# A change to a kernel

A Trainium2 kernel in raw Bass for eight cores. Each change is traced through the code before it is run; then its result is given, and at the end why.

## The inputs

From the reference program:

~~~python
kernel_name = 'mk_seq_postln_d1_jaxref_1024_fc5a3f'
def setup_inputs(seed: int = 0):
    np.random.seed(seed)
    _w = jnp.asarray
    def _L0_attn_setup():
        import jax, jax.numpy as jnp
        import numpy as np
        NUM_HEADS = 16
        key = jax.random.key(seed)
        ks = jax.random.split(key, 9)
        B, L, D = (8, 1024, 1024)
        H, dk, dv = (NUM_HEADS, 64, 64)
        s = 0.02
        return {'x': jax.random.normal(ks[0], (B, L, D), dtype=jnp.float32), 'Wq': jax.random.normal(ks[1], (D, H * dk), dtype=jnp.float32) * s, 'bq': jax.random.normal(ks[2], (H * dk,), dtype=jnp.float32) * s, 'Wk': jax.random.normal(ks[3], (D, H * dk), dtype=jnp.float32) * s, 'bk': jax.random.normal(ks[4], (H * dk,), dtype=jnp.float32) * s, 'Wv': jax.random.normal(ks[5], (D, H * dv), dtype=jnp.float32) * s, 'bv': jax.random.normal(ks[6], (H * dv,), dtype=jnp.float32) * s, 'Wo': jax.random.normal(ks[7], (H * dv, D), dtype=jnp.float32) * s, 'bo': jax.random.normal(ks[8], (D,), dtype=jnp.float32) * s}
    _L0_attn_in = _L0_attn_setup()
    def _L0_ffn_setup():
        import jax, jax.numpy as jnp
        import numpy as np
        EPS = 1e-05
        def _quantize(W):
            gamma = jnp.mean(jnp.abs(W))
            return jnp.clip(jnp.round(W / (gamma + EPS)), -1.0, 1.0)
        key = jax.random.key(seed)
        k_x, k_w1, k_b1, k_w2, k_b2 = jax.random.split(key, 5)
        n_embd = 1024
        d_ff = 4 * n_embd
        B, S = (4, 4096)
        bound1 = 1.0 / np.sqrt(n_embd)
        bound2 = 1.0 / np.sqrt(d_ff)
        x = jax.random.normal(k_x, (B, S, n_embd), dtype=jnp.float32)
        W1 = jax.random.uniform(k_w1, (d_ff, n_embd), jnp.float32, -bound1, bound1)
        b1 = jax.random.uniform(k_b1, (d_ff,), jnp.float32, -bound1, bound1)
        W2 = jax.random.uniform(k_w2, (n_embd, d_ff), jnp.float32, -bound2, bound2)
        b2 = jax.random.uniform(k_b2, (n_embd,), jnp.float32, -bound2, bound2)
        return {'x': x, 'W1': W1, 'b1': b1, 'W2': W2, 'b2': b2}
    _L0_ffn_in = _L0_ffn_setup()
    _d = {
        "L0_attn_x": _L0_attn_in["x"],
        "L0_attn_Wq": _L0_attn_in["Wq"],
        "L0_attn_bq": _L0_attn_in["bq"],
        "L0_attn_Wk": _L0_attn_in["Wk"],
        "L0_attn_bk": _L0_attn_in["bk"],
        "L0_attn_Wv": _L0_attn_in["Wv"],
        "L0_attn_bv": _L0_attn_in["bv"],
        "L0_attn_Wo": _L0_attn_in["Wo"],
        "L0_attn_bo": _L0_attn_in["bo"],
        "L0_ffn_W1": _L0_ffn_in["W1"],
        "L0_ffn_b1": _L0_ffn_in["b1"],
        "L0_ffn_W2": _L0_ffn_in["W2"],
        "L0_ffn_b2": _L0_ffn_in["b2"],
    }
    _x0 = _d["L0_attn_x"]
    _d["L0_attn_x"] = jax.random.normal(jax.random.fold_in(jax.random.key(seed), 1), (2, 8192, 1024), dtype=_x0.dtype)
    del _x0
    return _d
~~~

## The kernel

This version passes the check below. Parts that the changes do not touch are left out, as marked.

~~~python
import numpy as np
import concourse.bass as bass
import concourse.mybir as mybir
from concourse.bass_utils import run_bass_kernel_spmd
from contextlib import ExitStack
F32 = mybir.dt.float32
BF16 = mybir.dt.bfloat16
AF = mybir.ActivationFunctionType
ALU = mybir.AluOpType
AX = mybir.AxisListType
AP = bass.AP
NB = 4
NP = 16
STEPS = 32
QSTEPS = 64
PIECES = 2
BATCH = 4
HSTEPS = NP * STEPS
TOTAL = NB * HSTEPS
DRAIN = 3
# ... lines 21 to 27 stand in the diff
QN = 4096 * 1024
RECS = 2
NORMS = RECS + 3
# ... lines 31 to 46 stand in the diff
def value_step(p, g):
    if g < 6:
        r = (4, 4, 6, 6, 7, 7)[g]
    elif g == STEPS - 1:
        r = g + 2
    else:
        r = g + 3 if (g + 2) % BATCH == 1 else g + 2
    return STEPS * p + r
def sum_step(p, b):
    return STEPS * p + BATCH * b + BATCH + 1
assert all(value_step(0, g) < g + PTR for g in range(STEPS))
assert all(sum_step(0, g // BATCH) < g + PTR for g in range(STEPS))
VALUES = {}
for unit in range(NB * NP * STEPS):
    VALUES.setdefault(value_step(unit // STEPS, unit % STEPS), []).append((unit // STEPS, unit % STEPS))
SUMS = {sum_step(p, b): (p, b) for p in range(NB * NP) for b in range(STEPS // BATCH)}
def value_count(p, g):
    return STEPS * p + g + 1
def is_switch(group, k):
    return k % 8 == 4 if group[0] == "f2" else k == 8
def plan():
    at = {}
    for h in range(NB):
        need = sum(slots_of(g) for g in HEADS[h])
# ... lines 71 to 73 left out
        for g in HEADS[h]:
            G, n = GIDX[g], slots_of(g)
            if g == ("f1", h - 1, 0):
                free = max(free, s + LN_GAP)
            at[G] = []
            while len(at[G]) < n:
# ... lines 80 to 83 left out
                while s >= free and k < top and credit >= 1 and len(at[G]) < n:
                    if len(at[G]) == n - 1 and r in (1, 2, 3):
                        break
                    if k > 0 and is_switch(g, len(at[G])):
# ... lines 88 to 94 left out
        assert s <= HSTEPS * (h + 1) - 2, (h, s)
    return at
FILL_AT = plan()
FILL = [0] * (TOTAL + DRAIN)
for steps in FILL_AT.values():
    for one in steps:
        FILL[one] += 1
ENDS = {FILL_AT[G][-1]: G for G in range(NPRO, NATT)}
def bank(G):
    if G < NPRO:
        return G % 3, G - 3
    if G < NATT:
        return 0, (G - 1 if G > NPRO else 6)
    i = G - NATT
# ... lines 109 to 114 stand in the diff
                    or s % STEPS in (1, 2) or long and s % STEPS == 0)
    for p in range(NB * NP - 1):
        s = STEPS * (p + 1) + 4
        for k in range(NORMS):
            while not is_free(s, False):
                s += 1
            norm[s] = (p, k)
# ... lines 122 to 143 stand in the diff
CHUNK_INC = [chunk_inc(c) for c in range(48 * NB)]
STAGED = [g for g in PRO + ATT if g[0] == "q" or (g[0] in "kv" and g[1] >= 1)]
SIDX = {g: i for i, g in enumerate(STAGED)}
def staged_count(n, ring):
    return sum(32 if STAGED[k][0] == "q" else 16 for k in range(n + 1) if k % ring == n % ring)
SR = 3
KV_AT = 11
def build_nc():
    nc = bass.Bass("TRN2", target_bir_lowering=False)
    def dram(name, shape, dtype=F32, kind="ExternalInput"):
        return nc.dram_tensor(name, shape, dtype, kind=kind)
    xh = dram("x", [2048, 1024])
    xth = dram("xT", [NB, 128, 4096])
    wh = {k: dram(n, [128, 8192]) for k, n in (("q", "Wq"), ("k", "Wk"), ("v", "Wv"), ("o", "Wo"))}
    bqh, bkh, boh, b2h = (dram(n, [1024]) for n in ("bq", "bk", "bo", "b2"))
    bvh, b1h = dram("bv", [128, 8]), dram("b1", [128, 32])
    w1h, w2h = dram("W1", [16, 128, 2048]), dram("W2", [16, 128, 2048])
    yh = dram("y", [2048, 1024], kind="ExternalOutput")
    wq1h = dram("wq1", [16, 128, 2048], BF16, "Internal")
    wq2h = dram("wq2", [16, 128, 2048], BF16, "Internal")
# ... lines 164 to 170 stand in the diff
        nbytes = shape[-1] * (2 if dtype == BF16 else 4)
        off[0] = at + ((nbytes + 31) // 32) * 32
        assert off[0] <= 229344, f"sbuf overflow at {name}: {off[0]}"
        return nc.alloc_sbuf_tensor_at(name, shape, dtype, offset=at)
    K = alloc("K", [128, 4096], BF16)
    V = alloc("V", [128, 4096], BF16)
    ones = alloc("ones", [128, 32], BF16)
    Q = alloc("Q", [128, QR * 1024], BF16)
    PT = alloc("PT", [128, PTR * 1024], BF16)
    o_sb = alloc("o_sb", [128, 512], F32)
    u_sb = alloc("u_sb", [128, 256], F32)
    t_sb = alloc("t_sb", [128, 256], F32)
    rec = alloc("rec", [128, 256], F32)
    A2 = alloc("A2", [128, 4096], BF16)
    x1 = alloc("x1", [128, 4096], F32)
    bo_bc = alloc("bo_bc", [128, 1024], F32)
    b2_bc = alloc("b2_bc", [128, 1024], F32)
# ... lines 188 to 200 stand in the diff
    rstd = alloc("rstd", [128, 4], F32)
    vareps = alloc("vareps", [128, 1], F32)
    mhalf = alloc("mhalf", [128, 1], F32)
    warm = alloc("warm", [1, 16], F32)
    A0 = off[0]
    W = {"k": alloc("Wk_sb", [128, 8192], BF16), "v": alloc("Wv_sb", [128, 8192], BF16)}
    C0 = off[0]
    W["q"] = alloc("Wq_sb", [128, 8192], BF16)
    xT = [alloc(f"xT{i}", [128, 4096], BF16) for i in range(3)]
    bk_bc = alloc("bk_bc", [128, 1024], F32)
    bq_bc = alloc("bq_bc", [128, 1024], F32)
    off[0] = A0
    Wo = alloc("Wo_sb", [128, 8192], BF16)
    ring = [alloc(f"ring{i}", [128, 2048], BF16) for i in range(4)]
    assert off[0] == C0
    ring += [alloc(f"ring{i}", [128, 2048], BF16) for i in range(4, 6)]
    hT = alloc("hT", [128, 16384], BF16)
    x1T = alloc("x1T", [128, 4096], BF16)
    x1bf = [alloc(f"x1bf{i}", [128, 1024], BF16) for i in range(2)]
    with ExitStack() as es:
        E = es.enter_context
        psS = E(nc.psum_tensor("psS", [128, 2048], F32))
        psO = E(nc.psum_tensor("psO", [128, 1024], F32))
        psF = E(nc.psum_tensor("psF", [128, 1024], F32))
        def sem(name):
            return E(nc.semaphore(name))
        sW = {k: sem(f"sW{k}") for k in "kqvo"}
        sXT = [sem(f"sXT{i}") for i in range(3)]
        sBias, sBias2 = sem("sBias"), sem("sBias2")
        sStg = [sem(f"sStg{i}") for i in range(SR)]
        sQ = [sem(f"sQ{i}") for i in range(QR)]
        sK = [sem(f"sK{i}") for i in range(4)]
# ... lines 233 to 240 stand in the diff
        pS, pV, pF, pW, pX = sem("pS"), sem("pV"), sem("pF"), sem("pW"), sem("pX")
        pU = sem("pU")
        aExp = sem("aExp")
        vInit, vEv, vO, vRec, vMul = sem("vInit"), sem("vEv"), sem("vO"), sem("vRec"), sem("vMul")
        vHalf, vSwap, vSum = sem("vHalf"), sem("vSwap"), sem("vSum")
        vPrep, vGacc, vX1bf, vLn1, vY = sem("vPrep"), sem("vGacc"), sem("vX1bf"), sem("vLn1"), sem("vY")
        vMv, vOwn = sem("vMv"), sem("vOwn")
        gInit, gBo, gB2, gVar, gRstd = sem("gInit"), sem("gBo"), sem("gB2"), sem("gVar"), sem("gRstd")
        blk = E(nc.Block())
        def out_banks(G):
            i = bank(G)[0]
            if i == 0:
                return psF[:, 0:512], psF[:, 512:1024]
# ... lines 254 to 256 left out
        def _(e):
            def load_xt(h):
                e.dma_start(xT[h % 3][:, :], AP(xth, h * 524288, [[4096, 128], [1, 4096]])
                            ).then_inc(sXT[h % 3], 16)
            def load_w(k):
                e.dma_start(W[k][:, :], wh[k].ap()[:, :]).then_inc(sW[k], 16)
            e.memset(mhalf[:, :], -0.5).then_inc(gInit, 1)
            load_xt(0)
# ... lines 265 to 267 left out
            load_xt(1)
            load_xt(2)
            def load_x1(h, t):
                if h > 0:
                    e.wait_ge(sY[t], 16 * h)
                e.dma_start(x1[:, t * 1024:t * 1024 + 1024],
                            AP(xh, (h * 512 + t * 128) * 1024, [[1024, 128], [1, 1024]])).then_inc(sX1[t], 16)
            def add_bo(h, t):
                e.wait_ge(sX1[t], 16 * (h + 1))
                e.tensor_tensor(x1[:, t * 1024:t * 1024 + 1024], x1[:, t * 1024:t * 1024 + 1024],
                                bo_bc[:, :], ALU.add).then_inc(gBo, 1)
            def add_b2(h, t):
                e.wait_ge(vLn1, 4 * h + t + 1)
                e.tensor_tensor(x1[:, t * 1024:t * 1024 + 1024], x1[:, t * 1024:t * 1024 + 1024],
                                b2_bc[:, :], ALU.add).then_inc(gB2, 1)
            def inverse_std(t):
                inverse[0] += 1
                e.wait_ge(vMv, inverse[0])
                if inverse[0] > 1:
                    e.wait_ge(gRstd, inverse[0] - 1)
                e.tensor_scalar(vareps[:, :], mv[:, 2 * t + 1:2 * t + 2], LN_EPS, None, ALU.add).then_inc(gVar, 1)
                e.wait_ge(gVar, inverse[0])
                e.tensor_tensor(rstd[:, t:t + 1], vareps[:, :], mhalf[:, :], ALU.pow).then_inc(gRstd, 1)
            inverse = [0]
            e.wait_ge(gInit, 1)
            e.wait_ge(sBias2, 2 * 16)
            for s in range(TOTAL):
                if s in ENDS and GROUPS[ENDS[s]][0] == "o":
                    inverse_std(GROUPS[ENDS[s]][2])
                if s in ENDS and GROUPS[ENDS[s]][0] == "f2" and GROUPS[ENDS[s]][2] % 2 == 1:
                    inverse_std(GROUPS[ENDS[s]][2] - 1)
                    inverse_std(GROUPS[ENDS[s]][2])
                if s in ENDS:
# ... lines 301 to 310 stand in the diff
                            add_bo(0, t)
                    if kind == "o":
                        add_b2(h, i)
                    if kind == "f2" and i % 2 == 1:
                        load_x1(h + 1, i - 1)
# ... lines 316 to 324 stand in the diff
        def _(e):
            e.dma_start(bk_bc[:, :], AP(bkh, 0, [[0, 128], [1, 1024]])).then_inc(sBias, 16)
            e.dma_start(bq_bc[:, :], AP(bqh, 0, [[0, 128], [1, 1024]])).then_inc(sBias, 16)
            e.dma_start(bvc[:, :], bvh.ap()[:, :]).then_inc(sBias, 16)
            e.dma_start(b1c[:, :], b1h.ap()[:, :]).then_inc(sBias, 16)
            def store_stage(G):
                kind, h, m = GROUPS[G]
                e.wait_ge(vEv, 2 * G + 2)
                n = SIDX[kind, h, m]
                at = (n % SR) * 1024
                if kind == "v":
                    e.dma_start(AP(vsh, h * 524288 + m * 1024, [[4096, 128], [1, 1024]]),
                                stg[:, at:at + 1024]).then_inc(sStg[n % SR], 16)
                    return
                if kind == "k":
                    e.dma_start(AP(ksh, h * 524288 + m * 1024, [[4096, 128], [1, 1024]]),
                                stg[:, at:at + 1024]).then_inc(sStg[n % SR], 16)
                    return
                for par in range(2):
                    e.dma_start(AP(qsh, h * 524288 + (2 * m + par) * 1024, [[8192, 64], [1, 1024]]),
                                stg[64 * par:64 * par + 64, at:at + 1024]).then_inc(sStg[n % SR], 16)
            def load_q(p):
# ... lines 347 to 351 left out
                for par in range(2):
                    e.dma_start(Q[64 * par:64 * par + 64, (p % QR) * 1024:(p % QR) * 1024 + 1024],
                                AP(qsh, h * 524288 + j * 1024, [[8192, 64], [1, 1024]])).then_inc(sQ[p % QR], 16)
            def load_kv(h, m):
# ... lines 356 to 362 left out
                e.dma_start(K[:, m * 1024:m * 1024 + 1024],
                            AP(ksh, h * 524288 + m * 1024, [[4096, 128], [1, 1024]])).then_inc(sK[m], 16)
                e.wait_ge(pV, value_count(p, 8 * m + 7))
                e.dma_start(AP(V, m * 128, [[4096, 128], [512, 8], [1, 128]]),
                            AP(vsh, h * 524288 + m * 128, [[4096, 128], [512, 8], [1, 128]])).then_inc(sV[m], 16)
            def load_chunk(c):
                if c >= WR:
                    G, ends = chunk_group(c - WR)
                    if ends:
                        e.wait_ge(pF, G + 1)
                    else:
                        e.wait_ge(pW, CHUNK_INC[c - WR])
                else:
                    e.wait_ge(pF, GIDX["q", 3, 3] + 1)
                i = c % 48
                if i < 16:
                    e.dma_start(ring[c % WR][:, :], AP(wq1h, i * 262144, [[2048, 128], [1, 2048]])
                                ).then_inc(sRing[c % WR], 16)
                else:
                    e.dma_start(ring[c % WR][:, :], AP(wq2h, (i % 16) * 262144, [[2048, 128], [1, 2048]])
                                ).then_inc(sRing[c % WR], 16)
            def prep_load(i):
                if i >= CR:
                    e.wait_ge(vPrep, i - CR + 1)
                src = w1h if i % 64 < 32 else w2h
                e.dma_start(Wch[:, (i % CR) * 1024:(i % CR) * 1024 + 1024],
                            AP(src, (i % 32 // 2) * 262144 + (i % 2) * 1024, [[2048, 128], [1, 1024]])
                            ).then_inc(sWch[i % CR], 16)
            def prep_store(i):
# ... lines 392 to 403 stand in the diff
                                      x1bf[t % 2][:, :]).then_inc(sX1T[t % 2], 16)
            def store_y(h, t):
                e.wait_ge(vY, 4 * h + t + 1)
                e.dma_start(AP(yh, (h * 512 + t * 128) * 1024, [[1024, 128], [1, 1024]]),
                            x1[:, t * 1024:t * 1024 + 1024]).then_inc(sY[t], 16)
            store_stage(GIDX["q", 0, 0])
            load_q(0)
            load_q(1)
            e.wait_ge(pS, 1)
            e.dma_start(bo_bc[:, :], AP(boh, 0, [[0, 128], [1, 1024]])).then_inc(sBias2, 16)
            e.dma_start(b2_bc[:, :], AP(b2h, 0, [[0, 128], [1, 1024]])).then_inc(sBias2, 16)
            for i in range(CR):
                prep_load(i)
            chunk = 0
            for s in range(TOTAL):
                if s in ENDS:
                    G = ENDS[s]
                    kind, h, i = GROUPS[G]
                    if (kind, h, i) in SIDX:
                        store_stage(G)
                    if kind == "o":
                        transpose_x1(h, i)
                    if kind == "f2" and i % 2 == 1:
                        store_y(h, i - 1)
                        store_y(h, i)
                if s in PREP:
                    i = PREP[s]
                    if i + CR < 128:
# ... lines 432 to 439 stand in the diff
                    h = (s + STEPS) // HSTEPS
                    if 1 <= h < NB:
                        load_kv(h, ((s + STEPS) % HSTEPS - KV_AT) // 8)
                while chunk < 48 * NB:
                    if chunk >= WR:
                        G, ends = chunk_group(chunk - WR)
                        if G >= NATT:
                            break
                        i = (chunk - WR) % 48
                        last = FILL_AT[G][15 if i < 16 else (i - 16) % 8 * 8 + 7]
                    else:
                        last = ENDS_OF["q", 3, 3]
# ... lines 452 to 463 stand in the diff
            for t in range(4):
                store_y(NB - 1, t)
            for t in range(4):
                e.wait_ge(sY[t], 16 * NB)
        @blk.tensor
        def _(e):
            def group_wait(G, second):
                prev = bank(G)[1]
                if prev >= 0:
                    e.wait_ge(vEv, 2 * prev + 1 + second)
            def proj_operands(G, tile, kc, lo, hi):
                kind, h, i = GROUPS[G]
                w, x = W[kind], xT[h % 3]
                if kind == "v":
                    at = kc * 1024 + (2 * i + tile) * 128
                    return w[lo:hi, at:at + 128], x[lo:hi, kc * 512:kc * 512 + 512]
                at = kc * 1024 + tile * 512
                return x[lo:hi, kc * 512 + i * 128:kc * 512 + i * 128 + 128], w[lo:hi, at:at + 512]
            def out_operands(G, tile, m, lo, hi):
                t, at = GROUPS[G][2], m * 1024 + tile * 512
# ... lines 484 to 511 stand in the diff
                    e.wait_ge(vEv, 2 * G)
            def chunk_input(G, oc):
                _, h, i = GROUPS[G]
                c = 48 * h + 16 + 8 * i + oc // 4
                e.wait_ge(sRing[c % WR], 16 * (c // WR + 1))
            switches = [0]
            def filler_slots(G):
# ... lines 519 to 524 stand in the diff
                        for upper in range(2):
                            tile, out = outs[upper]
                            lo = 64 * upper
# ... lines 528 to 533 stand in the diff
                    if kind == "f2":
                        c, u = k // 8, k % 8
                        kc, side = 4 * c + u % 4, (u // 4 + c) % 2
                        if u == 0:
# ... lines 538 to 547 stand in the diff
                    elif is_switch(GROUPS[G], k + 1):
                        switches[0] += 1
                        last.then_inc(pX, 1)
                    elif kind == "f2" and k % 8 == 7:
                        last.then_inc(pW, 1)
                    yield
            def whole_group(G):
                kind = GROUPS[G][0]
                n = slots_of(GROUPS[G]) // 2
                X, Y = out_banks(G)
                group_inputs(G)
                for kc in range(n):
                    if kind == "f2" and kc % 4 == 0:
                        chunk_input(G, kc)
                    for tile, out in enumerate((X, Y)):
# ... lines 563 to 569 stand in the diff
                        mm.then_inc(pW, 1)
            def filler():
                for G in range(NPRO, NATT):
                    yield from filler_slots(G)
            def scores(s):
                p, g = s // STEPS, s % STEPS
                h, pq = p // NP, s // QSTEPS
                if s % QSTEPS == 0:
                    e.wait_ge(sQ[pq % QR], 32 * (pq // QR + 1))
                if p % NP == 0 and h >= 1 and g % 8 == 0:
# ... lines 580 to 587 stand in the diff
                    for u in range(2):
                        k = g * 128 + w * c
# ... lines 590 to 595 stand in the diff
                if g == 0 and p == 0:
                    e.wait_ge(vInit, 2)
                if g == 0 and p >= 1:
                    e.wait_ge(vO, p)
                if p % NP == 0 and h >= 1 and fb == 0:
                    e.wait_ge(sV[m], 16 * h)
                if p == NB * NP - 1 and g >= 30:
                    e.wait_ge(aExp, STEPS * p + g + 1)
                def weights(u, odd, half):
                    at = ((STEPS * p + g) % PTR) * 1024 + odd * 512 + half * 256
                    return PT[64 * u:64 * u + 64, at:at + 256]
                for odd in range(2):
                    v = fb * 512 + (2 * m + odd) * 64
                    for half in range(2):
                        for u in range(2):
                            last = e.matmul(psO[64 * half:64 * half + 64, 512 * u:512 * u + 256],
# ... lines 612 to 614 left out
                last.then_inc(pV, 1)
            def sums(p, b):
                if p == NB * NP - 1 and b == STEPS // BATCH - 1:
                    e.wait_ge(aExp, STEPS * (p + 1))
                for g in range(BATCH * b, BATCH * b + BATCH):
                    for half in range(2):
                        for odd in range(2):
                            to = 64 * half + 32 * odd
                            at = ((STEPS * p + g) % PTR) * 1024 + odd * 512 + half * 256
                            last = e.matmul(psO[to:to + 32, 256:512], ones[:, :], PT[:, at:at + 256],
                                            start=False, stop=(g == STEPS - 1),
                                            tile_position=(0, to), skip_group_check=True)
                last.then_inc(pU, 1)
            for G in range(NPRO):
                whole_group(G)
            fill = filler()
            for s in range(TOTAL + DRAIN):
                if s < TOTAL:
                    scores(s)
                for _ in range(FILL[s]):
                    next(fill)
                for p, g in VALUES.get(s, ()):
# ... lines 637 to 641 left out
            for G in range(NATT, len(GROUPS)):
                whole_group(G)
        @blk.scalar
        def _(e):
            e.wait_ge(vInit, 1)
            e.activation(warm[0:1, 8:16], warm[0:1, 0:8], AF.Exp)
            for s in range(TOTAL):
                e.activation(PT[:, (s % PTR) * 1024:(s % PTR) * 1024 + 1024],
                             psS[:, (s % 2) * 1024:(s % 2) * 1024 + 1024], AF.Exp, scale=SOFT_SCALE
                             ).then_inc(aExp, 1).wait_op(pS, s + 1, "sem-ge")
        @blk.vector
        def _(e):
            own = [0]
            def done(ins):
                own[0] += 1
                ins.then_inc(vOwn, 1)
# ... lines 658 to 669 stand in the diff
                        else:
                            if n >= SR and tile == 0:
                                e.wait_ge(sStg[n % SR], staged_count(n - SR, SR))
                            dst = stg[:, (n % SR) * 1024 + tile * 512:(n % SR) * 1024 + tile * 512 + 512]
                        if kind == "v":
                            ins = e.tensor_scalar(dst, ps, bvc[:, 2 * i + tile:2 * i + tile + 1], None, ALU.add)
                        else:
                            bias = bk_bc if kind == "k" else bq_bc
                            ins = e.tensor_tensor(dst, ps, bias[:, tile * 512:tile * 512 + 512], ALU.add)
                    elif kind == "o":
                        if tile == 0:
# ... lines 681 to 689 stand in the diff
                        if i % 2 == 0:
                            e.wait_ge(gB2, 4 * h + t + 1)
                        at = t * 1024 + (i % 2) * 512
                        ins = e.tensor_tensor(x1[:, at:at + 512], ps, x1[:, at:at + 512], ALU.add)
                    ins.then_inc(vEv, 1)
                if kind == "o":
                    moments(G, i)
                if kind == "f2" and i % 2 == 1:
                    moments(G, i - 1)
                    moments(G, i)
            def moments(G, t):
                e.wait_ge(vEv, 2 * G + 2)
                e.bn_stats(stats[:, 0:6], x1[:, t * 1024:t * 1024 + 512])
                done(e.bn_stats(stats[:, 6:12], x1[:, t * 1024 + 512:t * 1024 + 1024]))
# ... lines 704 to 707 left out
            def norm1(h, t):
# ... lines 709 to 711 left out
                if k >= 1:
                    e.wait_ge(sX1T[t % 2], 16 * k)
                x = x1[:, t * 1024:t * 1024 + 1024]
                e.tensor_scalar(x1bf[t % 2][:, :], x, mv[:, 2 * t:2 * t + 1], rstd[:, t:t + 1],
                                ALU.subtract, ALU.mult).then_inc(vX1bf, 1)
                e.wait_ge(vX1bf, 4 * h + t + 1)
                e.tensor_scalar(x, x, mv[:, 2 * t:2 * t + 1], rstd[:, t:t + 1],
                                ALU.subtract, ALU.mult).then_inc(vLn1, 1)
            def norm2(h, t):
                normed[0] += 1
                e.wait_ge(gRstd, normed[0])
                x = x1[:, t * 1024:t * 1024 + 1024]
                e.tensor_scalar(x, x, mv[:, 2 * t:2 * t + 1], rstd[:, t:t + 1],
                                ALU.subtract, ALU.mult).then_inc(vY, 1)
            def normalize(G):
                kind, h, i = GROUPS[G]
                if kind == "o":
                    norm1(h, i)
                elif kind == "f2" and i % 2 == 1:
                    norm2(h, i - 1)
# ... lines 732 to 738 stand in the diff
                                 ).then_inc(vPrep, 1)
                    if i % 32 == 31:
                        w = i // 32
                        e.wait_ge(vPrep, i + 1)
                        e.reduce_sum(gacc[:, w:w + 1], gcol[:, 32 * w:32 * w + 32], AX.X).then_inc(vGacc, 1)
# ... lines 744 to 760 stand in the diff
                    e.wait_ge(vMul, p)
                e.wait_ge(pU, STEPS // BATCH * (p + 1))
                e.tensor_copy(o_sb[:, :], psO[:, 0:512]).then_inc(vHalf, 1)
                e.wait_ge(vHalf, p + 1)
                e.tensor_tensor(o_sb[:, 0:256], psO[:, 512:768], o_sb[:, 0:256], ALU.add).then_inc(vO, 1)
            def swap_quarters(p):
                e.wait_ge(vO, p + 1)
                for q in range(4):
                    a, b = 32 * q, 32 * (q ^ 1)
                    e.tensor_copy(t_sb[a:a + 32, :], o_sb[b:b + 32, 256:512]).then_inc(vSwap, 1)
            def add_quarters(p):
                e.wait_ge(vSwap, 4 * (p + 1))
                e.tensor_tensor(u_sb[:, :], o_sb[:, 256:512], t_sb[:, :], ALU.add).then_inc(vSum, 1)
# ... lines 774 to 777 left out
            def divide(p):
                e.wait_ge(vRec, RECS * (p + 1))
                e.tensor_tensor(AP(A2, (p % NP) * 32, [[4096, 128], [512, 8], [1, 32]]),
                                o_sb[:, 0:256], rec[:, :], ALU.mult).then_inc(vMul, 1)
            def normalize_queries(p, k):
                if k == 0:
                    swap_quarters(p)
                elif k == 1:
                    add_quarters(p)
                elif k < RECS + 2:
                    invert(p, k - 2)
                else:
                    divide(p)
# ... lines 791 to 797 stand in the diff
                    evacuate(ENDS[s])
                if s - NORM_LAG in ENDS:
                    normalize(ENDS[s - NORM_LAG])
                if r == 2 and p >= 0:
                    take_sums(p)
                if s in NORM:
# ... lines 804 to 813 stand in the diff
                normalize_queries(p, k)
            for G in range(NATT, len(GROUPS)):
                evacuate(G)
                normalize(G)
    return nc
ENDS_OF = {GROUPS[G]: s for s, G in ENDS.items()}
def kernel(L0_attn_x, L0_attn_Wq, L0_attn_bq, L0_attn_Wk, L0_attn_bk,
           L0_attn_Wv, L0_attn_bv, L0_attn_Wo, L0_attn_bo,
           L0_ffn_W1, L0_ffn_b1, L0_ffn_W2, L0_ffn_b2):
    def f32(a):
        return np.ascontiguousarray(np.asarray(a, dtype=np.float32))
    def rows(w):
# ... lines 826 to 829 left out
    com = dict(
        Wq=rows(parted(L0_attn_Wq)), Wk=rows(L0_attn_Wk), Wv=rows(L0_attn_Wv), Wo=rows(L0_attn_Wo),
# ... lines 832 to 838 left out
    for c in range(8):
        xc = x[c * 2048:(c + 1) * 2048]
        xt = xc.reshape(NB, 64, 8, 8, 128).transpose(0, 4, 3, 2, 1).reshape(NB, 128, 4096)
        in_maps.append(dict(com, x=f32(xc), xT=f32(xt)))
# ... lines 843 to 845 left out
~~~

## The check

Each version is built for the chip and then run in the instruction-level simulator with its race detector on. The run must end, and the outputs must be finite and agree with the reference within bounds. A version can fail by a data race, a semaphore race, a deadlock, NaN or inf, wrong values, a read of memory that it has not written, or a refusal by the build. The simulator fills memory that was never written with NaN and refuses most reads of bytes that still belong to an earlier tile.

## Change 1, to the kernel above

~~~diff
--- before.py
+++ after.py
@@ -21,7 +21,9 @@
 PTR = 8
 QR = 3
 WR = 6
-CR = 3
+CR = 4
+QO = 8
+EARLY = 6
 O_AT = 25
 SOFT_SCALE = float(2.0 ** -10)
 LN_EPS = 1e-5
@@ -31,16 +33,20 @@
 NORM_LAG = 3
 LN_GAP = 13
 def slots_of(group):
-    return 64 if group[0] == "f2" else 16
+    return 64 if group[0] == "f2" else 1 if group[0] == "t" else 16
 def ffn_groups(h):
     return ([("o", h, t) for t in range(4)] + [("f1", h, i) for i in range(16)]
             + [("f2", h, i) for i in range(4)])
+TOKENS = {"f1": (0, 512), "fa": (0, 384), "fb": (384, 512)}
 PRO = ([("k", 0, m) for m in range(4)] + [("q", 0, 0)] + [("v", 0, f) for f in range(4)])
 HEADS = [[("q", 0, m) for m in range(1, 4)] + [("k", h, m) for h in range(1, 4) for m in range(4)]
-         + [("v", h, f) for h in range(1, 4) for f in range(4)]
+         + [("t", 0, 0)] + [("v", 1, f) for f in range(4)] + [("v", 2, f) for f in range(4)] + [("t", 0, 1)]
+         + [("v", 3, f) for f in range(4)]
          + [("q", h, m) for h in range(1, 4) for m in range(4)]] + [ffn_groups(h) for h in range(3)]
+HEADS[3] = HEADS[3] + [("o", 3, t) for t in range(3)]
 ATT = [g for head in HEADS for g in head]
-TAIL = ffn_groups(3)
+TAIL = ([("fa", 3, i) for i in range(2)] + [("o", 3, 3)] + [("fa", 3, i) for i in range(2, EARLY)] + [("fb", 3, i) for i in range(EARLY)]
+        + [("f1", 3, i) for i in range(EARLY, 16)] + [("f2", 3, i) for i in range(4)])
 GROUPS = PRO + ATT + TAIL
 GIDX = {g: i for i, g in enumerate(GROUPS)}
 NPRO, NATT = len(PRO), len(PRO) + len(ATT)
@@ -109,6 +115,7 @@
     return i % 3, (G - 3 if i >= 3 else G - 1 if i == 0 else -1)
 def side_plan():
     ends = set(ENDS)
+    ends_of = {GROUPS[G]: s for s, G in ENDS.items()}
     norm, prep = {}, {}
     def is_free(s, long):
         return not (s in norm or s in ends or s - 1 in ends or s + 1 in ends
@@ -122,22 +129,24 @@
             s += 1
     s = 6
     for i in range(128):
-        if i in (32, 64):
-            s += 14
+        if i == 64:
+            s = max(s, ends_of["t", 0, 0] + 2)
         while not is_free(s, i >= 64) or i >= 64 and s + 1 in norm:
             s += 1
         prep[s] = i
-        s += 4 if i < 64 else 3
+        s += 3
     return norm, prep
 NORM, PREP = side_plan()
 NORMED = {p: s for s, (p, k) in NORM.items() if k == NORMS - 1}
 assert all(NORMED[NP * h - 1] < HSTEPS * h + O_AT for h in range(1, NB))
-THR_AT = {s: i // 32 for s, i in PREP.items() if i in (31, 63)}
 PREP_AT = {i: s for s, i in PREP.items()}
+for w, (summed, used) in enumerate(((31, 64), (63, 96))):
+    at = next(s for s, G in ENDS.items() if GROUPS[G] == ("t", 0, w))
+    assert PREP_AT[summed] + 4 <= at < PREP_AT[used]
 def chunk_group(c):
     h, i = c // 48, c % 48
     if i < 16:
-        return GIDX["f1", h, i], True
+        return GIDX["fb" if h == 3 and i < EARLY else "f1", h, i], True
     return GIDX["f2", h, (i - 16) // 8], (i - 16) % 8 == 7
 def chunk_inc(c):
     return sum(1 for k in range(c + 1) if not chunk_group(k)[1])
@@ -164,7 +173,6 @@
     qsh = dram("qs", [NB, 64, 8192], BF16, "Internal")
     ksh = dram("ks", [NB, 128, 4096], BF16, "Internal")
     vsh = dram("vs", [NB, 128, 4096], BF16, "Internal")
-    gscrh = dram("gscr", [256], F32, "Internal")
     off = [16512]
     def alloc(name, shape, dtype):
         at = off[0]
@@ -188,13 +196,12 @@
     stg = alloc("stg", [128, SR * 1024], BF16)
     Wch = alloc("Wch", [128, CR * 1024], F32)
     tq = alloc("tq", [128, 1024], BF16)
-    qout = alloc("qout", [128, 2048], BF16)
+    qout = alloc("qout", [128, QO * 1024], BF16)
     b1c = alloc("b1c", [128, 32], F32)
     bvc = alloc("bvc", [128, 8], F32)
     gcol = alloc("gcol", [128, 64], F32)
     gacc = alloc("gacc", [128, 2], F32)
-    grow = alloc("grow", [128, 128], F32)
-    gsum = alloc("gsum", [128, 2], F32)
+    ones32 = alloc("ones32", [128, 128], F32)
     thr = alloc("thr", [128, 4], F32)
     stats = alloc("stats", [128, 12], F32)
     mv = alloc("mv", [128, 8], F32)
@@ -233,8 +240,7 @@
         sV = [sem(f"sV{i}") for i in range(4)]
         sRing = [sem(f"sRing{i}") for i in range(WR)]
         sWch = [sem(f"sWch{i}") for i in range(CR)]
-        sQw = [sem(f"sQw{i}") for i in range(2)]
-        sGs, sGr = sem("sGs"), sem("sGr")
+        sQw = [sem(f"sQw{i}") for i in range(QO)]
         sX1 = [sem(f"sX1{i}") for i in range(4)]
         sY = [sem(f"sY{i}") for i in range(4)]
         sX1T = [sem(f"sX1T{i}") for i in range(2)]
@@ -301,10 +307,14 @@
                     kind, h, i = GROUPS[ENDS[s]]
                     if (kind, h, i) == ("q", 0, 3):
                         e.wait_ge(pF, ENDS[s] + 1)
-                        load_xt(3)
+                        for c in range(8):
+                            e.dma_start(xT[0][:, 512 * c:512 * c + 512],
+                                        AP(xth, 3 * 524288 + 512 * c, [[4096, 128], [1, 512]])).then_inc(sXT[0], 16)
                     if (kind, h, i) == ("k", 3, 3):
                         e.wait_ge(pF, ENDS[s] + 1)
-                        e.dma_start(Wo[:, :], wh["o"].ap()[:, :]).then_inc(sW["o"], 16)
+                        for c in range(16):
+                            e.dma_start(Wo[:, 512 * c:512 * c + 512], wh["o"].ap()[:, 512 * c:512 * c + 512]
+                                        ).then_inc(sW["o"], 16)
                         for t in range(4):
                             load_x1(0, t)
                         for t in range(4):
@@ -316,9 +326,8 @@
                         load_x1(h + 1, i)
                         add_bo(h + 1, i - 1)
                         add_bo(h + 1, i)
-            for t in range(4):
-                inverse_std(t)
-                add_b2(NB - 1, t)
+            inverse_std(3)
+            add_b2(NB - 1, 3)
             for t in range(4):
                 inverse_std(t)
         @blk.sync
@@ -392,12 +401,7 @@
                 e.wait_ge(vPrep, i + 1)
                 dst = wq1h if i % 64 < 32 else wq2h
                 e.dma_start(AP(dst, (i % 32 // 2) * 262144 + (i % 2) * 1024, [[2048, 128], [1, 1024]]),
-                            qout[:, (i % 2) * 1024:(i % 2) * 1024 + 1024]).then_inc(sQw[i % 2], 16)
-            def threshold(w):
-                e.wait_ge(vGacc, w + 1)
-                e.dma_start(AP(gscrh, 128 * w, [[1, 128], [1, 1]]), gacc[:, w:w + 1]).then_inc(sGs, 16)
-                e.wait_ge(sGs, 16 * (w + 1))
-                e.dma_start(grow[:, :], AP(gscrh, 128 * w, [[0, 128], [1, 128]])).then_inc(sGr, 16)
+                            qout[:, (i % QO) * 1024:(i % QO) * 1024 + 1024]).then_inc(sQw[i % QO], 16)
             def transpose_x1(h, t):
                 e.wait_ge(vX1bf, 4 * h + t + 1)
                 e.dma_start_transpose(AP(x1T, t * 128, [[4096, 128], [512, 8], [1, 128]]),
@@ -432,8 +436,6 @@
                         prep_load(i + CR)
                     if i >= 64:
                         prep_store(i)
-                if s in THR_AT:
-                    threshold(THR_AT[s])
                 if s % QSTEPS == 20 and 2 <= s // QSTEPS + 1 < NB * 8:
                     load_q(s // QSTEPS + 1)
                 if (s - KV_AT) % 8 == 0 and KV_AT <= (s + STEPS) % HSTEPS < KV_AT + STEPS:
@@ -452,12 +454,11 @@
                     if max(last, PREP_AT[65 + 2 * min(chunk, 31)]) > s:
                         break
                     if chunk < 48:
-                        e.wait_ge(sQw[0], 16 * min(chunk + 1, 32))
-                        e.wait_ge(sQw[1], 16 * min(chunk + 1, 32))
+                        for i in (2 * min(chunk, 31), 2 * min(chunk, 31) + 1):
+                            e.wait_ge(sQw[i % QO], 16 * (i // QO + 1))
                     load_chunk(chunk)
                     chunk += 1
-            for t in range(4):
-                transpose_x1(NB - 1, t)
+            transpose_x1(NB - 1, 3)
             while chunk < 48 * NB:
                 load_chunk(chunk)
                 chunk += 1
@@ -484,28 +485,28 @@
                 return A2[lo:hi, m * 512 + t * 128:m * 512 + t * 128 + 128], Wo[lo:hi, at:at + 512]
             def ffn1_operands(G, tile, kc, lo, hi):
                 _, h, i = GROUPS[G]
-                at = tile * 1024 + kc * 128
-                return ring[(48 * h + i) % WR][lo:hi, at:at + 128], x1T[lo:hi, kc * 512:kc * 512 + 512]
+                at, (a, b) = tile * 1024 + kc * 128, TOKENS[GROUPS[G][0]]
+                return ring[(48 * h + i) % WR][lo:hi, at:at + 128], x1T[lo:hi, kc * 512 + a:kc * 512 + b]
             def ffn2_operands(G, tile, oc, lo, hi):
                 _, h, i = GROUPS[G]
                 c = 48 * h + 16 + 8 * i + oc // 4
                 at = oc * 512 + (i // 2 * 2 + tile) * 128
                 return hT[lo:hi, at:at + 128], ring[c % WR][lo:hi, (oc % 4) * 512:(oc % 4) * 512 + 512]
             OPERANDS = {"k": proj_operands, "q": proj_operands, "v": proj_operands, "o": out_operands,
-                        "f1": ffn1_operands, "f2": ffn2_operands}
+                        "f1": ffn1_operands, "fa": ffn1_operands, "fb": ffn1_operands, "f2": ffn2_operands}
             def group_inputs(G):
                 kind, h, i = GROUPS[G]
-                if kind in "kqv" and (i == 0 or G == NPRO):
-                    e.wait_ge(sXT[h % 3], 16 * (h // 3 + 1))
+                if kind in ("k", "q", "v") and (i == 0 or G == NPRO):
+                    e.wait_ge(sXT[h % 3], 144 if h == 3 else 16)
                     e.wait_ge(sW[kind], 16)
                 if kind == "o":
                     if i == 0:
-                        e.wait_ge(sW["o"], 16)
+                        e.wait_ge(sW["o"], 256)
                     e.wait_ge(vMul, NP * h + 4 * i + 4)
-                if kind == "f1":
+                if kind in ("f1", "fa", "fb"):
                     if i == 0:
                         e.wait_ge(sX1T[0], 32 * (h + 1))
-                        e.wait_ge(sX1T[1], 32 * (h + 1))
+                        e.wait_ge(sX1T[1], 32 * (h + 1) - 16 * (kind == "fa"))
                     c = 48 * h + i
                     e.wait_ge(sRing[c % WR], 16 * (c // WR + 1))
                 if kind == "f2" and i == 0:
@@ -519,6 +520,14 @@
                 kind = GROUPS[G][0]
                 n = slots_of(GROUPS[G])
                 X, Y = out_banks(G)
+                if kind == "t":
+                    w = GROUPS[G][2]
+                    e.wait_ge(vInit, 3)
+                    e.wait_ge(vGacc, w + 1)
+                    group_wait(G, 1)
+                    e.matmul(X[:, 0:1], ones32[:, :], gacc[:, w:w + 1], start=True, stop=True).then_inc(pF, 1)
+                    yield
+                    return
                 def pair(kc, outs):
                     w = 128 // PIECES
                     for c in range(PIECES):
@@ -528,6 +537,10 @@
                             st, mv_ = OPERANDS[kind](G, tile, kc, lo, lo + 64)
                             last = e.matmul(out[w * c:w * c + w, :], st[:, w * c:w * c + w], mv_,
                                             start=(k == 0), stop=(k == n - 1), tile_position=(lo, w * c))
+                            if k == 0 and c == 0 and bank(G)[1] >= 0:
+                                last.wait_op(vEv, 2 * bank(G)[1] + 1 + tile, "sem-ge")
+                            if c == 0 and is_switch(GROUPS[G], k):
+                                last.wait_op(pX, switches[0], "sem-ge")
                     return last
                 group_inputs(G)
                 for k in range(n):
@@ -538,10 +551,6 @@
                             chunk_input(G, kc)
                     else:
                         kc, side = k % 8, k // 8
-                    if is_switch(GROUPS[G], k):
-                        e.wait_ge(pX, switches[0])
-                    if k == 0:
-                        group_wait(G, 1)
                     last = pair(kc, ((0, X), (1, Y)) if side == 0 else ((1, Y), (0, X)))
                     if k == n - 1:
                         last.then_inc(pF, 1)
@@ -563,7 +572,8 @@
                         if kc == 0:
                             group_wait(G, tile)
                         st, mv_ = OPERANDS[kind](G, tile, kc, 0, 128)
-                        mm = e.matmul(out, st, mv_, start=(kc == 0), stop=(kc == n - 1))
+                        a, b = TOKENS.get(kind, (0, 512))
+                        mm = e.matmul(out[:, a:b], st, mv_, start=(kc == 0), stop=(kc == n - 1))
                     if kc == n - 1:
                         mm.then_inc(pF, 1)
                     elif kind == "f2" and kc % 4 == 3:
@@ -580,8 +590,6 @@
                     e.wait_ge(sK[g // 8], 16 * h)
                 if s == 0:
                     e.wait_ge(vEv, 2 * NPRO)
-                if s >= 2:
-                    e.wait_ge(aExp, s - 1)
                 at, q = (s % 2) * 1024, (pq % QR) * 1024 + (p % 2) * 512
                 w = 128 // PIECES
                 for c in range(PIECES):
@@ -590,6 +598,8 @@
                         last = e.matmul(psS[w * c:w * c + w, at + 512 * u:at + 512 * u + 512],
                                         K[64 * u:64 * u + 64, k:k + w], Q[64 * u:64 * u + 64, q:q + 512],
                                         start=True, stop=True, tile_position=(64 * u, w * c))
+                        if s >= 2 and c == 0:
+                            last.wait_op(aExp, s - 1, "sem-ge")
                 last.then_inc(pS, 1)
             def values(p, g):
                 h, m, fb = p // NP, g // 8, g % 8
@@ -658,12 +668,20 @@
                 e.wait_ge(vOwn, own[0])
             e.memset(warm[0:1, 0:8], 0.0).then_inc(vInit, 1)
             e.memset(ones[:, :], 1.0).then_inc(vInit, 1)
+            e.memset(ones32[:, :], 1.0).then_inc(vInit, 1)
             def evacuate(G):
                 kind, h, i = GROUPS[G]
                 X, Y = out_banks(G)
                 e.wait_ge(pF, G + 1)
+                if kind == "t":
+                    c1, c2 = 0.5 / QN, 0.5 * LN_EPS
+                    e.tensor_scalar(thr[:, 2 * i:2 * i + 1], X[:, 0:1], c1, c2, ALU.mult, ALU.add).then_inc(vEv, 1)
+                    e.tensor_scalar(thr[:, 2 * i + 1:2 * i + 2], X[:, 0:1], -c1, -c2, ALU.mult, ALU.add
+                                    ).then_inc(vEv, 1)
+                    e.wait_ge(vEv, 2 * G + 2)
+                    return
                 for tile, ps in enumerate((X, Y)):
-                    if kind in "kqv":
+                    if kind in ("k", "q", "v"):
                         n, at = SIDX.get((kind, h, i)), i * 1024 + tile * 512
                         if n is None:
                             dst = K[:, at:at + 512] if kind == "k" else V[:, at:at + 512]
@@ -681,9 +699,9 @@
                             e.wait_ge(gBo, 4 * h + i + 1)
                         at = i * 1024 + tile * 512
                         ins = e.tensor_tensor(x1[:, at:at + 512], ps, x1[:, at:at + 512], ALU.add)
-                    elif kind == "f1":
-                        oc = 2 * i + tile
-                        ins = e.tensor_scalar(hT[:, oc * 512:oc * 512 + 512], ps, b1c[:, oc:oc + 1], 0.0,
+                    elif kind in TOKENS:
+                        oc, (a, b) = 2 * i + tile, TOKENS[kind]
+                        ins = e.tensor_scalar(hT[:, oc * 512 + a:oc * 512 + b], ps[:, a:b], b1c[:, oc:oc + 1], 0.0,
                                               ALU.add, ALU.max)
                     else:
                         t = i // 2 * 2 + tile
@@ -732,7 +750,7 @@
                     norm2(h, i)
             def prepare(i):
                 c = (i % CR) * 1024
-                q = (i % 2) * 1024
+                q = (i % QO) * 1024
                 e.wait_ge(sWch[i % CR], 16 * (i // CR + 1))
                 if i < 64:
                     e.reduce_sum(gcol[:, i:i + 1], Wch[:, c:c + 1024], AX.X, apply_absolute_value=True
@@ -744,17 +762,11 @@
                     return
                 w = i % 64 // 32
                 e.wait_ge(vPrep, i)
-                if i >= 66:
-                    e.wait_ge(sQw[i % 2], 16 * ((i - 64) // 2))
+                if i >= 64 + QO:
+                    e.wait_ge(sQw[i % QO], 16 * ((i - 64) // QO))
                 done(e.tensor_scalar(tq[:, :], Wch[:, c:c + 1024], thr[:, 2 * w + 1:2 * w + 2], None, ALU.is_lt))
                 e.scalar_tensor_tensor(qout[:, q:q + 1024], Wch[:, c:c + 1024], thr[:, 2 * w:2 * w + 1], tq[:, :],
                                        ALU.is_gt, ALU.subtract).then_inc(vPrep, 1)
-            def threshold(w):
-                e.wait_ge(sGr, 16 * (w + 1))
-                done(e.reduce_sum(gsum[:, w:w + 1], grow[:, :], AX.X))
-                c1, c2 = 0.5 / QN, 0.5 * LN_EPS
-                e.tensor_scalar(thr[:, 2 * w:2 * w + 1], gsum[:, w:w + 1], c1, c2, ALU.mult, ALU.add)
-                done(e.tensor_scalar(thr[:, 2 * w + 1:2 * w + 2], gsum[:, w:w + 1], -c1, -c2, ALU.mult, ALU.add))
             def take_sums(p):
                 e.wait_ge(pV, value_count(p, STEPS - 1))
                 if p >= 1:
@@ -791,7 +803,6 @@
             e.wait_ge(sBias, 4 * 16)
             for G in range(NPRO):
                 evacuate(G)
-            thr_due = {}
             for s in range(TOTAL):
                 p, r = s // STEPS - 1, s % STEPS
                 if s in ENDS:
@@ -804,10 +815,6 @@
                     normalize_queries(*NORM[s])
                 if s in PREP:
                     prepare(PREP[s])
-                    if s in THR_AT:
-                        thr_due[s + 11] = THR_AT[s]
-                if s in thr_due:
-                    threshold(thr_due[s])
             p = NB * NP - 1
             take_sums(p)
             for k in range(NORMS):
~~~

### Trace

1. Hunks, in order.
- Constants: `CR` 3→4, new `QO = 8`, `EARLY = 6`.
- Groups: one-slot kind "t" in head 0; `o(3,0..2)` move into `HEADS[3]`; the tail gains "fa" (tokens 0..384) and "fb" (384..512).
- `side_plan`: prep step 3, prep 64 placed after `t(0,0)`, new asserts; `chunk_group` names "fb".
- `gscr`, `grow`, `gsum`, `sGs`, `sGr` go; `ones32` arrives; `qout` gets 8 slots, `sQw` 8 semaphores.
- Pool queue: `xT[0]` in 8 DMAs, `Wo` in 16, shorter tail.
- Sync queue: `threshold` goes, `sQw` waits re-indexed, tail transposes only t=3.
- PE: "t" matmul; vEv, pX and aExp waits move onto matmuls by `wait_op`; fa/fb column ranges.
- Vector: `ones32` memset, "t" evacuation into `thr`, fa/fb evacuation, old `threshold` goes.

2. Space. From 16512: K, V, ones, Q, PT give 55488; o_sb through rec 60608; A2 and x1 85184; bo_bc and b2_bc 93376; stg 99520; Wch (16384) 115904; tq 117952; qout (16384) 134336; the small tiles add 1248, so A0 = 135584. First layout: two weights to C0 = 168352, Wq, three xT, two biases end at 217504. Second layout: Wo and four rings reach 168352, which equals C0; two rings, hT, x1T, two x1bf end at 221600. The limit is 229344, so it fits.

3. Split loads. `xT[0]` receives 16 from `load_xt(0)` and 8·16 = 128 for head 3, total 144, and the wait is `144 if h == 3`. `Wo` receives 16·16 = 256, and the wait is 256. Both waits ask for full totals.

4. Weight preparation. At i = 64 the `qout` slot is 0 with no wait; at i = 72 the wait is `sQw[0]` ≥ 16·(8//8) = 16, the store of i = 64; at i = 127 it is `sQw[7]` ≥ 16·7 = 112, the store of i = 119. Chunk 0 waits for i = 0 and 1 (16 each); chunk 31 for i = 62 and 63, slots 6 and 7, 16·8 = 128. Both counts agree with eight stores per slot. `Wch` uses `i % CR` on both sides, and its reload wait `vPrep ≥ i - CR + 1` follows CR.

5. Tail tokens. fa(3,0) needs transposes t = 0, 1, 2. `sX1T[0]` ≥ 128 covers t = 0, 2. `sX1T[1]` ≥ 128 − 16 = 112 is 96 from three heads plus t = 1; t = 3 can add only after norm1(3,3), which comes behind o(3,3) on PE. The t = 3 transpose writes columns 384..511 of each 512 block, while fa reads 0..383. fb(3,0) waits for 128 before those columns are read. hT is written in two disjoint ranges, and f2(3,0) waits `vEv ≥ 2 * G`. This closes.

6. Tail queues. Could sync block at `transpose_x1(3,3)` while PE lacks fa weights? Chunks 144..149 depend on chunks 138..143, groups in ATT, so they are issued inside the loop; chunk 150 depends on fb(3,0) and is left until after that transpose. PE reaches o(3,3) after fa(3,0) and fa(3,1), which need chunks 144 and 145. No cycle. On Pool, t = 0..2 are handled at their ENDS, then `inverse_std(3)`, `add_b2(3,3)`, then the four final ones.

7. o(3,2) is now the last ATT group. Its norm1 is emitted at end + `NORM_LAG` = 3, so the end must be at most 2044. The printed assert allows an `s` of 2046. The pacing lines of `plan` are left out, so this is not decided. Its input wait is vMul ≥ 60, p = 59, complete well before the end of head 3.

8. wait_op in `scores`. `aExp ≥ s - 1` sits on both c = 0 matmuls. At s = 2 it asks for 1, the exp of step 0, which read the same half of psS. The c = 1 matmuls come behind, and the Trainium skill's TensorE page states that matmuls start and complete in program order. Closed. The same holds for pX: at k = 8 the first matmul issued carries the wait for the count made at k = 7.

9. wait_op for vEv. Formerly `group_wait(G, 1)` held the whole pair until `vEv ≥ 2*prev + 2`. Now at k = 0 the X matmul waits `2*bank(G)[1] + 1 + tile` with tile = 0, thus 2·prev + 1, and Y waits 2·prev + 2. For an ordinary previous group the first evacuation instruction reads X and the second Y, so releasing X after the first is sound: X and Y are `psF[:, 0:512]` and `psF[:, 512:1024]`, separate 2 KiB banks.

10. Does that hold when the previous group is "t"? Its evacuation is
`e.tensor_scalar(thr[:, 2 * i:2 * i + 1], X[:, 0:1], c1, c2, ...).then_inc(vEv, 1)` and then
`e.tensor_scalar(thr[:, 2 * i + 1:2 * i + 2], X[:, 0:1], -c1, -c2, ...).then_inc(vEv, 1)`.
Both read X. With G the index of t(0,0), the first raises vEv to 2G+1 and the second to 2G+2. The next group, v(1,0), is G+1; `bank` returns `(0, G)` for it, the same psF pair. Its first matmul into X, with `start=True`, waits only for vEv ≥ 2G+1. It writes `out[0:64, 0:512]`, which contains column 0 that the second tensor_scalar still reads on partitions 0..63.

11. Does anything else order the two? v(1,0) has i == 0, so `group_inputs` waits `sXT[1]` and `sW["v"]`, DMA semaphores set long before. Scores in between wait `aExp`, raised by ScalarE. `values` waits vO only at g = 0, at r = 4, and that increment follows `take_sums` at r = 2. The final slot of t cannot fall at r = 1, 2, 3, so a t slot followed promptly by v(1,0) gets no such wait in between; the planner lines that would show the exact steps are left out, and no printed line forces one. The vector's `e.wait_ge(vEv, 2 * G + 2)` holds only the vector queue. The same pattern recurs at t(0,1) and v(3,0).

12. The "t" matmul itself: it waits vInit 3, vGacc w+1 and the full `group_wait(G, 1)`; `ones32` and `gacc` are fp32 SBUF tiles, and output `X[:, 0:1]` is fp32 PSUM. Legal, and the sum over partitions is broadcast correctly. The asserts keep prep 63 before t(0,1) and prep 64 after t(0,0).

13. Weighing. Space, counts, ring reuse and tail order close. The undecided end step of o(3,2) would bite only late. The first fault lies in head 0: the X matmul after a "t" group is released by the first of two reads of X, so a PSUM write and a VectorE read of one bank lie unordered. The PSUM page warns that TensorE and VectorE meeting in one bank and quadrant is a collision. The race detector is expected to report this as a data race.

Verdict before the run: it fails with a data race (chance of passing: 8 in 100).

### Result

The version failed with a data race.

~~~text
PsumBankConflict: PSUM bank conflict (core 0): PE WRITE(psF) and the earlier DVE READ(psF) both use PSUM bank 6, partitions 0-31, and nothing orders them: the earlier instruction is DVE instruction #151 and engine PE is only synchronized with DVE instructions through #150.
Prior Instruction I-47537 : DVE TensorScalarPtr out=[dt.float32@thr_65_set+1:[[4, 128], [1, 1]]] in=[dt.float32@psF_set:[[1024, 128], [1, 1]], -0.00000011920928955078125, -0.000005] op0=AluOpType.mult reverse0=False op1=AluOpType.add reverse1=False apply_transpose=False is_tensor_scalar_addr=False is_scalar_tensor_tensor=False is_tensor_tensor_scan=False negate_second_output=False  update:S[vEv]++1
Current Instruction I-5892 :  PE Matmult wait:S[vEv]>=49 out=[dt.float32@psF_set:[[1024, 64], [1, 512]]] in=[dt.bfloat16@xT1_76_set:[[4096, 64], [1, 512]], dt.bfloat16@Wv_sb_73_set:[[8192, 64], [1, 64]]] start_tensor_calc=True stop_tensor_calc=False tile_size=(64, 64) tile_position=(0, 0) 
~~~

## Trying a fix

Step 10 found this fault. The PE wait vEv >= 49 is 2*24 + 1, with t(0,0) at index 24; DVE instruction #150 made that count, while #151, writing thr from column 1, still reads psF. The wait must be 50, and 68 instead of 67 after t(0,1).

~~~diff
--- before.py
+++ after.py
@@ -539,5 +539,7 @@
                                             start=(k == 0), stop=(k == n - 1), tile_position=(lo, w * c))
                             if k == 0 and c == 0 and bank(G)[1] >= 0:
-                                last.wait_op(vEv, 2 * bank(G)[1] + 1 + tile, "sem-ge")
+                                prev = bank(G)[1]
+                                need = 2 if GROUPS[prev][0] == "t" else 1 + tile
+                                last.wait_op(vEv, 2 * prev + need, "sem-ge")
                             if c == 0 and is_switch(GROUPS[G], k):
                                 last.wait_op(pX, switches[0], "sem-ge")
~~~

After a "t" group the X matmul now waits for both reads of X; every other group keeps its waits for X and Y separately. The full count is what the older group_wait asked for, and the vector queue reaches it without needing the following group, so no cycle arises. No space or count changes. The remaining risk is a fault hidden behind the first: the end step of o(3,2) from left-out planner lines, or the new tail. Chance of passing: 80 in 100.

The patched version passed the check.

The pass confirms the cure in the simulator; the patched version was not run on a chip. After each "t" group the X matmul now waits until both reads of X are done, which is needed order. Other groups keep the separate waits for X and Y, so no part of the change is given up. With both reads of X kept, a cure placed in `evacuate` would have to keep the total of two counts for a "t" group and raise neither before the second read of X is done. The wait of 68 after t(0,1) passed too, though no run reported that place.

## Why change 1 failed

The rule comes from the code and the message: the first count of `vEv` for a group means "X is free" only if it is raised by the last instruction that reads X, or by one ordered after it, which holds for the other kinds. In the passing kernel there was no "t", and `group_wait(G, 1)` held out for both counts.

A chip can be harmed: the PSUM page has TensorE and VectorE in one bank and quadrant at once raise `PSUM_COLLISION` and return wrong reads, here a wrong `thr`. Whether the timing meets it is not run.

The trace in hindsight. The forecast before the failing run was right, by the right cause. Steps 10 and 11 decided it, and both hold.

Recounted: the space total 221600, the 144 and 256 DMA counts, the `sQw` waits 16, 112 and 128, and `vMul` 60.

Step 7 left the end step of o(3,2) undecided because lines of `plan` are left out; the patched version keeps those lines and passed, which settles it in the simulator. Step 11 also leaned on the unseen planner for the exact steps. The recurrence at t(0,1) and v(3,0) follows from the same lines, but the failing run did not report it; the patch covers it, since its condition tests the kind of the preceding group.

To carry over. When a wait for a whole group is split into one wait per bank, check for every kind of preceding group that the count releasing a bank is raised by the last instruction that reads that bank, or by one ordered after it.
